# A change to a kernel

A Trainium2 kernel in raw Bass. Each change is traced through the code before it is run; then its result is given, and at the end why.

## The inputs

From the reference program:

~~~python
kernel_name = 'mk_decoder_preln_d1_seqx_r4_fae1e5'
~~~

The reference program's inputs, by name, type and shape:

~~~text
x: float32 [2, 1024, 256]
ctx_768: float32 [2, 154, 192]
L0_attn_Wq: float32 [256, 256]
L0_attn_bq: float32 [256]
L0_attn_Wk: float32 [256, 256]
L0_attn_bk: float32 [256]
L0_attn_Wv: float32 [256, 256]
L0_attn_bv: float32 [256]
L0_attn_Wo: float32 [256, 256]
L0_attn_bo: float32 [256]
L0_xattn_w_q: float32 [256, 1024]
L0_xattn_w_k: float32 [192, 1024]
L0_xattn_w_v: float32 [192, 1024]
L0_xattn_w_o: float32 [1024, 256]
L0_xattn_b_o: float32 [256]
L0_ffn_w_router: float32 [16, 256]
L0_ffn_gate_up_proj: float32 [16, 256, 1024]
L0_ffn_down_proj: float32 [16, 512, 256]
L0_ffn_w_gate: float32 [512, 256]
L0_ffn_w_up: float32 [512, 256]
L0_ffn_w_down: float32 [256, 512]
~~~

## The kernel

This version passes the check below. Parts that the changes do not touch are left out, as marked.

~~~python
from contextlib import ExitStack
import numpy as np
import concourse.bass as bass
from concourse import mybir
F32 = mybir.dt.float32
BF16 = mybir.dt.bfloat16
F32R = mybir.dt.float32r
U32 = mybir.dt.uint32
I32 = mybir.dt.int32
ALU = mybir.AluOpType
ACT = mybir.ActivationFunctionType
AX = mybir.AxisListType
P = 128
B, S, C = 2, 1024, 256
CB = 4
CT = CB * P
NCH = B * S // CT
FC = C // P
NBLK = B * S // P
EPS = 1e-5
NEG = -1.0e30
H, HD = 16, 16
GH = 4
NG = B * H // GH
VW = 32
SELF_SCALE = HD ** -0.5
Q_PART = (0, 0, 0, 1, 1, 2)
K_PART = (0, 1, 2, 0, 1, 0)
NPROD = len(Q_PART)
RUNS = ((0, 3), (3, 2), (5, 1))
KROWS = NPROD * HD
KROWS_M = KROWS + 3
QB = S // P
STEPS = [(qc, kb) for qc in range(S // CT) for kb in [*range(qc * CB, (qc + 1) * CB), *range(qc * CB)]]
NST = len(STEPS)
UNITS = [(h, qb) for h in range(GH) for qb in (0,1,2,3,4,5,6,7)]
NU = len(UNITS)
UNITS_AT = {2: 4, 3: 4, 4: 4, 5: 4, 6: 4, 7: 4, 8: 4, 9: 4}
UNIT_STEPS = list(UNITS_AT)
assert sum(UNITS_AT.values()) == NU
SPLIT_STEP = UNIT_STEPS[-1] + 1
TURN_STEP = (CB + 1, 1)
TURNS = NU + 3
P_SLOTS, S_SLOTS = 8, 3
XH, XD = 16, 64
SK, CD = 154, 192
CK = CD // 2
PAIRS = XH // 2
PK = 2 * SK
KC = 103
NKC = 3
XI = XH * XD
XSCALE = XD ** -0.5
XU = PAIRS * CB
T_LAG, PV_LAG = 3, 5
E, F = 16, 512
FF = F // P
WS = 4
NT = B * S // P + E - 1
NTT = NT + NT % 2
assert NT % 2 == 1 and NT % WS == WS - 1
def bcast_rows(v):
    return v.rearrange("(o n) -> o n", o=1).to_broadcast((P, v.shape[0]))
def build(nc, x, ctxT, wq, bq, wk, bk, wv, bv, wo, bo, wqx, wkx, wvx, wox, box, wr, wgu, wdn, wsg, wsu, wsd, out):
    parts_d = nc.dram_tensor("qk_parts", (3, 2, B, C, S), BF16, kind="Internal").ap()
    vx_d = nc.dram_tensor("cross_values", (B, SK, XI), F32, kind="Internal").ap()
    xg_d = nc.dram_tensor("expert_rows_in", (NT * P, C), F32, kind="Internal").ap()
    yg_d = nc.dram_tensor("expert_rows_out", (NT * P, C), F32, kind="Internal").ap()
    with ExitStack() as ctx:
        def sb(name, shape, dt=F32, where=ctx):
            return where.enter_context(nc.sbuf_tensor(name, shape, dt))
        def sem(name):
            return ctx.enter_context(nc.semaphore(name))
        x_all = sb("x_all", [P, NBLK, C])
        ident = sb("ident", [P, P])
# ... lines 76 to 78 left out
        before = sb("before", [P, P], BF16)
# ... lines 80 to 137 left out
                wsd_h, wsd_l = sb("wsd_h", [P, FF, C], F32R, late), sb("wsd_l", [P, FF, C], F32R, late)
                wr_hl = sb("wr_hl", [P, FC, 2 * E], F32R, late)
        with ExitStack() as moe:
            sgl = sb("sgl", [P, 2, CT], F32, moe)
            prod = sb("prod", [P, 2, CT], F32, moe)
            shT_h = sb("shT_h", [P, FF, CT], F32R, moe)
            shT_l = sb("shT_l", [P, FF, CT], F32R, moe)
            xnT_h = sb("xnT_h", [P, FC, B * S], F32R, moe)
            xnT_l = sb("xnT_l", [P, FC, B * S], F32R, moe)
            lgT = sb("lgT", [2 * E, B * S], F32, moe)
            lg_all = sb("lg_all", [P, NBLK, E], F32, moe)
            mx = sb("mx", [P, NBLK], F32, moe)
            emx = sb("emx", [P, NBLK], F32, moe)
# ... lines 151 to 160 left out
            ends = sb("ends", [P, E], F32, moe)
# ... lines 162 to 166 left out
            eotf = sb("eotf", [1, NTT], F32, moe)
            eot = sb("eot", [1, NTT], I32, moe)
            used = sb("used", [1, NTT], F32, moe)
            usedn = sb("usedn", [1, 2], F32, moe)
            filled = sb("filled", [1, 2], I32, moe)
            act_s = [sb(f"act{s}", [P, FF, P], F32, moe) for s in range(2)]
            hT = [sb(f"hT{s}", [P, FF, P], F32, moe) for s in range(2)]
            yo = [sb(f"yo{s}", [P, C], F32, moe) for s in range(2)]
            xgT = [sb(f"xgT{s}", [P, FC, P], F32, moe) for s in range(2)]
            xg = [sb(f"xg{s}", [P, C], F32, moe) for s in range(WS)]
            wgu_s = [sb(f"wgu{s}", [P, FC, 2 * F], F32, moe) for s in range(WS)]
            wdn_s = [sb(f"wdn{s}", [P, FF, C], F32, moe) for s in range(WS)]
        ps = ctx.enter_context(nc.psum_tensor("ps", [P, 8, 512], F32))
        passed_wait = {e: sem(f"passed_{e}") for e in ("dve", "pool", "pe")}
        def wait_apart(eng, name, which, value):
            eng.wait_ge(which, value)
            eng.sem_inc(passed_wait[name], 1)
        class Use:
            def __init__(self, n, slot):
                self.n, self.slot = n, slot
        def use_before(j):
            return Use(j, j % 2)
        def units_of(k):
            first = sum(n for kk, n in UNITS_AT.items() if kk < k)
            return range(first, first + UNITS_AT[k])
        def use_of(g, s, what, u=0, last=False):
            before_out = units_of(TURN_STEP[0])[-1] + 1
            j = {"unit": u + (u >= before_out), "out0": before_out, "max": NU + 1, "out1": NU + 2}[what]
            if last:
                j = {"out0": 0, "out1": 1}[what]
            return Use(g * TURNS + (NU + 1 + j), (NU + 1 + s * TURNS + j) % 2)
        MT_ALL = NU + 1 + (NG - 1) * TURNS + 2 + 2
        class Chain:
            def __init__(self, eng, name):
                self.eng, self.sem, self.base, self.n = eng, sem(name), 0, 0
            def add(self, ins):
                ins.then_inc(self.sem, 1)
                self.n += 1
            def wait(self):
                self.eng.wait_ge(self.sem, self.base + self.n)
            def wait_apart(self, name):
                wait_apart(self.eng, name, self.sem, self.base + self.n)
            def turn(self, i, per):
                self.start, self.per = self.base + self.n, per
                self.base, self.n = i * per + self.start, 0
            def turned(self, turns):
                assert self.n == self.per, (self.n, self.per)
                self.base, self.n = self.start + turns * self.per, 0
# ... lines 215 to 245 left out
        wox_done, x2_ready, xn3_ready, lg_ready = sem("wox_done"), sem("x2_ready"), sem("xn3_ready"), sem("lg_ready")
        mxl_ready, exp_ready, oh_ready, rank_ready, tno_ready = sem("mxl_ready"), sem("exp_ready"), sem("oh_ready"), sem("rank_ready"), sem("tno_ready")
        xs_ready, pos_ready, eot_ready, scattered = sem("xs_ready"), sem("pos_ready"), sem("eot_ready"), sem("scattered")
        gs_ready, us_ready, gs_silu, hs_ready, us_taken, ds_ready, ds_taken = (sem(n) for n in ("gs_ready", "us_ready", "gs_silu", "hs_ready", "us_taken", "ds_ready", "ds_taken"))
        w_in = [sem(f"w_in{s}") for s in range(WS)]
        xg_in = [sem(f"xg_in{s}") for s in range(WS)]
        te_ready, xgT_ready, ge_ready, ue_ready, silu_ready, he_ready, de_ready, yo_ready = (sem(n) for n in ("te_ready", "xgT_ready", "ge_ready", "ue_ready", "silu_ready", "he_ready", "de_ready", "yo_ready"))
        yo_out = [sem(f"yo_out{s}") for s in range(2)]
        gathered = [sem(f"gathered{n}") for n in range(4)]
        filled_ready = sem("filled_ready")
        out_ready, stored = sem("out_ready"), sem("stored")
        block = ctx.enter_context(nc.Block())
        @block.sync
        def _(sp):
            def rows(w):
                return w.rearrange("(t p) n -> p t n", p=P)
            def load_context_and_weights():
# ... lines 263 to 268 left out
                for n, b_ in enumerate((bq, bk)):
                    sp.dma_start(bqk[:, 2 * n:2 * n + 2], b_.rearrange("(t p) -> p t", p=P), allow_slow_non_contiguous=True).then_inc(in_qkv, 16)
                sp.dma_start(bv_s[:], bcast_rows(bv)).then_inc(in_qkv, 16)
                sp.dma_start(bo_s[:], bcast_rows(bo)).then_inc(in_rest, 16)
# ... lines 273 to 276 left out
                for t in range(NT):
                    sp.dma_start(xg_d[t * P:(t + 1) * P, :], zeros[:]).then_inc(zero_rows, 16)
                for t in range(E, NT):
                    sp.dma_start(yg_d[t * P:(t + 1) * P, :], zeros[:]).then_inc(zero_rows, 16)
            def store_parts(b, cc):
                c = b * 2 + cc
                for j, (ready, done) in enumerate(((hi_ready, hi_out), (mid_ready, mid_out), (lo_ready, lo_out))):
                    for qk in range(2):
                        dst = parts_d[j, qk, bass.ds(b, 1), :, bass.ds(cc * CT, CT)].rearrange("o (m p) t -> p (o m) t", p=P)
                        if qk == 0:
                            sp.wait_ge(ready, c + 1)
                        sp.dma_start(dst, qp[:, j, 2 * qk:2 * qk + 2, :]).then_inc(done, 16)
            def load_stacks(g, s):
                for part, st, qk in ((Q_PART, qst, 0), (K_PART, kst, 1)):
                    for j, n in RUNS:
                        if qk == 0:
                            src = parts_d[part[j]:part[j] + 1, qk].to_broadcast((n, B, C, S))
                        else:
                            src = parts_d[part[j]:part[j] + n, qk]
                        src = src.rearrange("a b (g d h) t -> a (b g) d (h t)", h=GH, d=HD)[:, bass.ds(g, 1)]
                        sp.dma_start(st[s][HD * j:HD * (j + n), :, :].rearrange("p h t -> p (h t)"),
                                     src.rearrange("a o d n -> a (o d) n")).then_inc(q_in[s], 16)
            def load_shift(g, s):
                sp.wait_ge(shift_ready, g + 1)
                for j in range(3):
                    sp.dma_start(qst[s][KROWS + j:KROWS + j + 1, :, :].rearrange("o h (b q) -> o (h b) q", q=P),
                                 nmp[:, j, :]).then_inc(shift_in[s], 16)
# ... lines 304 to 313 left out
            for done in (hi_out, mid_out, lo_out):
                sp.wait_ge(done, 32 * (NCH // 2 + 2))
            load_stacks(0, 0)
            store_parts(1, 1)
            load_stacks(1, 1)
            for done in (hi_out, mid_out, lo_out):
                sp.wait_ge(done, 32 * (NCH + 1))
            load_shift(0, 0)
            load_shift(1, 1)
# ... lines 323 to 335 left out
            with sp.Fori(0, B) as b:
# ... lines 337 to 339 left out
                for rows_, c, h, k0 in (((0, KC), 0, 0, 0), ((0, SK - KC), 1, 0, KC), ((SK - KC, KC), 1, 1, 0),
                                        ((0, SK - r), 2, 1, r)):
                    n = rows_[1] - rows_[0]
                    sp.dma_start(vx[rows_[0]:rows_[1], :, c, XD * h:XD * h + XD], src[k0:k0 + n, :, h, :]).then_inc(vx_in, 16)
                del r
            sp.wait_ge(eot_ready, 1)
            sp.wait_ge(scattered, 16 * NBLK)
            def load_tile(t, s):
                e = sp.value_load(eot[0:1, bass.ds(t, 1)], min_val=0, max_val=E - 1)
                row = sp.snap(t)
                sp.dma_start(xg[s][:], xg_d.rearrange("(t p) c -> t p c", p=P)[bass.ds(row, 1)].rearrange("o p c -> (o p) c")).then_inc(xg_in[s], 16)
                sp.dma_start(wgu_s[s][:], wgu[bass.ds(e, 1)].rearrange("o (t p) n -> p (o t) n", p=P)).then_inc(w_in[s], 16)
                sp.dma_start(wdn_s[s][:], wdn[bass.ds(e, 1)].rearrange("o (t p) n -> p (o t) n", p=P)).then_inc(w_in[s], 16)
            for s in range(WS):
                if s == WS - 1:
                    sp.wait_ge(ds_taken, NCH + 1)
                load_tile(s, s)
            with sp.Fori(1, NT // WS) as i:
                for s in range(WS):
                    sp.wait_ge(de_ready, i * WS + (s + 1 - WS))
                    load_tile(i * WS + s, s)
            for t in range(NT // WS * WS, NT):
                sp.wait_ge(de_ready, t + 1 - WS)
                load_tile(t, t % WS)
            for n in range(4):
                sp.wait_ge(out_ready, n + 1)
                sp.dma_start(out.rearrange("b (k p) c -> p (b k) c", p=P)[:, 4 * n:4 * n + 4, :], x_all[:, 4 * n:4 * n + 4, :]).then_inc(stored, 16)
            sp.wait_ge(stored, 64)
            for s in range(2):
                sp.wait_ge(yo_out[s], 16 * ((NT + 1 - s) // 2 + 1))
        @block.gpsimd
        def _(pool):
            chain = Chain(pool, "pool_chain")
            def do(ins):
                chain.add(ins)
                chain.wait()
            def tri(t, op, fill, base=0):
                return pool.affine_select(out=t[:], in_=t[:], compare_op=op, fill=fill, base=base,
                                          pattern=[[-1, P]], channel_multiplier=1)
            def powers(ready, done, turn):
                wait_apart(pool, "pool", ready, turn + 1)
                do(pool.tensor_scalar(vpe[:], mv[:, :, 1], EPS, None, ALU.add))
                pool.tensor_tensor(rstd[:], vpe[:], mhalf[:], ALU.pow).then_inc(done, 1)
            do(pool.memset(zeros[:], 0.0))
            pool.sem_inc(ready_zero, 1)
# ... lines 385 to 417 left out
            def copy_values(g, s):
                src = v_all[:].rearrange("p b g k n -> p (b g) k n")[:, bass.ds(g, 1)].rearrange("p o k (h d) -> p (o k) h d", h=GH)
                pool.tensor_copy(vp[s][:, :, :, 0:HD], src).then_inc(vp_ready[s], 1)
# ... lines 421 to 478 left out
        def _(act):
# ... lines 480 to 502 left out
            def exps(g, k):
                qc, kb = STEPS[k]
                n = (qc + 1) * CT - max(qc * CT, kb * P)
                act.wait_ge(pv_done, g * NST + (k + 1))
                for h in range(GH):
                    v = k * GH + h
                    act.wait_ge(s_ready, g * (NST * GH) + (v + 1))
                    act.activation(probs[:, v % P_SLOTS, 0:n], ps[:, 4 + v % S_SLOTS, 0:n], ACT.Exp, scale=SELF_SCALE).then_inc(p_ready, 1)
# ... lines 511 to 513 left out
            def copy_output(g, qc):
                act.wait_ge(pv_done, g * NST + ((CB, NST)[qc] + 2))
                act.copy(osb[:, qc, :], ps[:, 7, :]).then_inc(o_copied, 1)
            def steps_from_2(g):
                for k in range(2, NST):
                    exps(g, k)
                    if k == CB:
                        copy_output(g, 0)
# ... lines 522 to 540 left out
            with act.Fori(0, NCH) as c:
# ... lines 542 to 544 left out
                for u in range(XU + PV_LAG + 2):
# ... lines 546 to 561 left out
                    if w % CB == CB - 1 and w > 0 and w // CB % 2 == 0 and w // CB < PAIRS:
                        act.wait_ge(ox_ready, c * PAIRS + (w // CB + 1))
                        act.copy(qT[:, w // CB, :], ps[:, 2, :]).then_inc(ox_act, 1)
            def copy_turned(c):
                act.wait_ge(t3_ready, c + 1)
                act.copy(xnT_h[:, :, c * CT:(c + 1) * CT], ps[:, 4 + c % 2 * 2:6 + c % 2 * 2, :]).then_inc(xnT3_ready, 1)
            def silu_shared(c):
                for m in range(FF + 1):
                    if m < FF:
                        act.wait_ge(gs_ready, c * FF + (m + 1))
                        act.wait_ge(hs_ready, c * FF + (m + 1))
                        act.activation(sgl[:, m % 2, :], ps[:, (2, 6)[m % 2], :], ACT.Silu).then_inc(gs_silu, 1)
                    if m >= 1:
                        act.wait_ge(prod_ready, c * FF + m)
                        act.copy(shT_h[:, m - 1, :], prod[:, (m - 1) % 2, :]).then_inc(shh_ready, 1)
            for c in range(2):
                copy_turned(c)
# ... lines 579 to 581 left out
            for n in range(2):
                act.wait_ge(lgT_ready, 2 * n + 2)
                act.copy(lgT[:, 2 * n * CT:2 * (n + 1) * CT], ps[0:2 * E, 2 * n:2 * n + 2, :]).then_inc(lgT_taken, 1)
            silu_shared(1)
            act.wait_ge(mxl_ready, 1)
# ... lines 587 to 592 left out
            for s in range(2):
                act.sem_inc(yo_out[s], 16)
            act.wait_ge(zero_rows, 16 * (2 * NT - E))
            def put_rows(t, s, i1):
                act.wait_ge(de_ready, t + 1)
                act.wait_ge(yo_out[s], i1 * 16)
                act.copy(yo[s][:], ps[:, 6 + s, 0:C]).then_inc(yo_ready, 1)
                dst = yg_d.rearrange("(t p) c -> t p c", p=P)[bass.ds(t, 1)].rearrange("o p c -> (o p) c")
                act.wait_ge(yo_ready, t + 1)
                act.dma_start(dst, yo[s][:]).then_inc(yo_out[s], 16)
            def silu(t, s):
                act.wait_ge(ge_ready, t + 1)
                act.activation(act_s[s][:], ps[:, 2 + 2 * s, :].rearrange("p (f q) -> p f q", f=FF), ACT.Silu).then_inc(silu_ready, 1)
            silu(0, 0)
            with act.Fori(0, NT // 2) as i:
                silu(i * 2 + 1, 1)
                put_rows(i * 2, 0, i + 1)
                silu(i * 2 + 2, 0)
                put_rows(i * 2 + 1, 1, i + 1)
            put_rows(NT - 1, 0, NT // 2 + 1)
        @block.tensor
        def _(pe):
            def mm(out_, lhsT, rhs, start, stop):
                return pe.matmul(out_, lhsT, rhs, start=start, stop=stop, skip_group_check=True)
            pe.wait_ge(in_ctx, 48)
# ... lines 618 to 624 left out
            for n in range(8):
# ... lines 626 to 631 left out
                ins.then_inc(vc_ready, 1)
            def turn_rows(src, bank, done):
                for k in range(CB):
                    for f in range(FC):
                        ins = pe.transpose(ps[:, bank + f, k * P:(k + 1) * P], src(k, f), ident[:])
                ins.then_inc(done, 1)
            pe.wait_ge(ready_const, 1)
            pe.wait_ge(in_qkv, 96)
# ... lines 640 to 657 left out
            def max_unit(use, s, u):
                h, qb = UNITS[u]
                keys = (qb + 1) * P
                slot = 2 * use.slot
                pe.wait_ge(m_taken, use.n + 1)
                lhsT = qst[s][0:KROWS, h, qb * P:(qb + 1) * P]
                for k0 in range(0, keys, 512):
                    n = min(512, keys - k0)
                    mm(ps[:, slot + k0 // 512, 0:n], lhsT, kst[s][0:KROWS, h, k0:k0 + n], True, False)
                d = qb * P
                mm(ps[:, slot + d // 512, d % 512:d % 512 + P], identb[:], maskq[:], False, True).then_inc(m_ready, 1)
            def turn_max(use):
                pe.wait_ge(m_taken, use.n + 2)
                pe.transpose(ps[:, 2 * use.slot, 0:P], nmax[:], ident[:]).then_inc(m_ready, 1)
            def turn_output(use, g, qc):
                pe.wait_ge(o_copied, g * 2 + (qc + 2))
                pe.wait_ge(m_taken, use.n + 1)
                for k in range(CB):
                    ins = pe.transpose(ps[:, 2 * use.slot, k * P:(k + 1) * P], osb[:, qc, k * P:(k + 1) * P], ident[:])
                ins.then_inc(m_ready, 1)
# ... lines 678 to 691 left out
            def values(g, s, k):
                qc, kb = STEPS[k]
                q0 = max(qc * CT, kb * P)
                n = (qc + 1) * CT - q0
                if k in (0, CB):
                    pe.wait_ge(o_copied, g * 2 + (qc + 1))
                pe.wait_ge(p_ready, g * (NST * GH) + (k * GH + GH + S_SLOTS))
                for h in range(GH):
                    ins = mm(ps[VW * h:VW * h + VW, 7, q0 - qc * CT:CT], vp[s][:, kb, h, :], probs[:, (k * GH + h) % P_SLOTS, 0:n],
                             k in (0, CB), k in (CB - 1, NST - 1))
                ins.then_inc(pv_done, 1)
# ... lines 703 to 709 left out
            def first_steps(g, s, i1):
                pe.wait_ge(vp_ready[s], i1)
                pe.wait_ge(shift_in[s], i1 * 48)
                scores(g, s, 0)
# ... lines 714 to 719 left out
                        def some(h):
                            for u in units[len(units) * h // GH:len(units) * (h + 1) // GH]:
                                max_unit(use_of(g, s, "unit", u), 1 - s, u)
# ... lines 723 to 730 left out
            def turn_group(g, s, next_i1):
                steps_from_2(g, s, next_i1)
                first_steps(g + 1, 1 - s, next_i1)
                values(g, s, NST - 1)
                scores(g + 1, 1 - s, 1)
                turn_output(use_of(g, s, "out1"), g, 1)
                values(g + 1, 1 - s, 0)
# ... lines 738 to 750 left out
            def project(c):
                pe.wait_ge(yT_ready, c + 1)
                for k in range(CB):
                    for f in range(FC):
                        ins = mm(ps[:, 2 + c % 2 * 2 + k // 2, k % 2 * C:(k % 2 + 1) * C], yT[c % 2][:, f, k * P:(k + 1) * P], wo_s[:, f, :], f == 0, f == FC - 1)
                ins.then_inc(wo_done, 1)
            def turn_normed(c):
                pe.wait_ge(xn2_ready, c + 1)
                if c >= 1:
                    pe.wait_ge(xnT2_ready, c)
                turn_rows(lambda k, f: xn_all[:, c * CB + k, f * P:(f + 1) * P], 6, t2_ready)
# ... lines 762 to 818 left out
            def turn_for_moe(c):
                pe.wait_ge(xn3_ready, c + 1)
                if c >= 2:
                    pe.wait_ge(xnT3l_ready, c - 1)
                turn_rows(lambda k, f: xn_all[:, c * CB + k, f * P:(f + 1) * P], 4 + c % 2 * 2, t3_ready)
            def shared_expert(c):
                xh = xnT_h[:, :, bass.ds(c * CT, CT)]
                xl = xnT_l[:, :, bass.ds(c * CT, CT)]
                def by_parts(out_, parts, start, stop):
                    for n, (a, b_) in enumerate(parts):
                        ins = mm(out_, a, b_, start and n == 0, stop and n == 2)
                    return ins
                for m in range(FF):
                    pe.wait_ge(gs_silu, c * FF + (m + 1))
                    for f in range(FC):
                        wh, wl = wsg_h[:, f, m * P:(m + 1) * P], wsg_l[:, f, m * P:(m + 1) * P]
                        ins = by_parts(ps[:, (2, 6)[m % 2], :], ((wh, xh[:, f, :]), (wh, xl[:, f, :]), (wl, xh[:, f, :])), f == 0, f == FC - 1)
                    ins.then_inc(gs_ready, 1)
                    pe.wait_ge(us_taken, c * FF + (m + 1))
                    for f in range(FC):
                        wh, wl = wsu_h[:, f, m * P:(m + 1) * P], wsu_l[:, f, m * P:(m + 1) * P]
                        ins = by_parts(ps[:, (3, 7)[m % 2], :], ((wh, xh[:, f, :]), (wh, xl[:, f, :]), (wl, xh[:, f, :])), f == 0, f == FC - 1)
                    ins.then_inc(us_ready, 1)
                pe.wait_ge(ds_taken, c + 1)
                for m in range(FF):
                    pe.wait_ge(shl_ready, c * FF + (m + 1))
                    for k in range(CB):
                        h, l = (t[:, m, k * P:(k + 1) * P] for t in (shT_h, shT_l))
                        ins = by_parts(ps[:, 4 + k // 2, k % 2 * C:(k % 2 + 1) * C],
                                       ((h, wsd_h[:, m, :]), (h, wsd_l[:, m, :]), (l, wsd_h[:, m, :])),
                                       m == 0 and k % 2 == 0, m == FF - 1)
                ins.then_inc(ds_ready, 1)
# ... lines 851 to 854 left out
            shared_expert(0)
            pe.wait_ge(ds_taken, 2)
            for c in range(2, NCH):
                turn_for_moe(c)
# ... lines 859 to 878 left out
            ins.then_inc(rank_ready, 1)
            with pe.Fori(2, NCH) as c:
                shared_expert(c)
            def turn_tile(t, s, i1):
                pe.wait_ge(xg_in[s], i1 * 16)
                for f in range(FC):
                    ins = pe.transpose(ps[:, s % 2, f * P:(f + 1) * P], xg[s][:, f * P:(f + 1) * P], ident[:])
                ins.then_inc(te_ready, 1)
            def gate_up(t, s, i1):
                pe.wait_ge(w_in[s], i1 * 32)
                pe.wait_ge(xgT_ready, t + 1)
                for half, done in ((0, ge_ready), (1, ue_ready)):
                    for m in range(FF):
                        for f in range(FC):
                            ins = mm(ps[:, 2 + 2 * (s % 2) + half, m * P:(m + 1) * P], wgu_s[s][:, f, half * F + m * P:half * F + (m + 1) * P],
                                     xgT[s % 2][:, f, :], f == 0, f == FC - 1)
                    ins.then_inc(done, 1)
            def down(t, s):
                pe.wait_ge(he_ready, t + 1)
                for m in range(FF):
                    ins = mm(ps[:, 6 + s % 2, 0:C], hT[s % 2][:, m, :], wdn_s[s][:, m, :], m == 0, m == FF - 1)
                ins.then_inc(de_ready, 1)
            pe.wait_ge(ds_taken, NCH + 1)
            turn_tile(0, 0, 1)
            gate_up(0, 0, 1)
            turn_tile(1, 1, 1)
            def tile(t, s, i):
                gate_up(t + 1, (s + 1) % WS, i + 1 + (s + 1) // WS)
                down(t, s)
                turn_tile(t + 2, (s + 2) % WS, i + 1 + (s + 2) // WS)
            with pe.Fori(0, NT // WS) as i:
                for s in range(WS):
                    tile(i * WS + s, s, i)
            for t in range(NT // WS * WS, NT):
                if t + 1 < NT:
                    gate_up(t + 1, (t + 1) % WS, (t + 1) // WS + 1)
                down(t, t % WS)
                if t + 2 < NT:
                    turn_tile(t + 2, (t + 2) % WS, (t + 2) // WS + 1)
        @block.vector
        def _(dve):
            chain = Chain(dve, "dve_chain")
            def do(ins):
                chain.add(ins)
                chain.wait()
            def norm(block_of, out_of, var, rst, done, turn):
                for k in range(CB):
                    ins = dve.bn_stats(stats[:, k, :], block_of(k))
# ... lines 927 to 932 left out
                for k in range(CB):
                    for o in out_of(k):
                        ins = dve.tensor_scalar(o, block_of(k), mv[:, k, 0:1], rstd[:, k:k + 1], ALU.subtract, ALU.mult)
                ins.then_inc(done, 1)
            dve.sem_inc(v_taken, 1)
            dve.sem_inc(qf_free, 1)
# ... lines 939 to 977 left out
            def take_max(use, u):
                h, qb = UNITS[u]
                keys = (qb + 1) * P
                slot = 2 * use.slot
                dve.wait_ge(m_ready, use.n + 1)
                dve.tensor_reduce(nmax[:, h * QB + qb:h * QB + qb + 1], ps[:, slot:slot + 2, :].rearrange("p a n -> p (a n)")[:, 0:keys], AX.X, ALU.max,
                                  negate=True).then_inc(m_taken, 1)
            def split_max(use):
                dve.wait_ge(m_ready, use.n + 1)
                t = ps[0:NU, 2 * use.slot, 0:P]
                do(dve.tensor_copy(nmp[:, 0, :], t))
                dve.tensor_tensor(nmr[:], t, nmp[:, 0, :], ALU.subtract).then_inc(m_taken, 1)
                dve.wait_ge(m_taken, use.n + 3)
                do(dve.tensor_copy(nmp[:, 1, :], nmr[:]))
                dve.tensor_tensor(nmp[:, 2, :], nmr[:], nmp[:, 1, :], ALU.subtract).then_inc(shift_ready, 1)
            def take_output(use, i, s, qc):
                dve.wait_ge(m_ready, use.n + 1)
                o = ps[:, 2 * use.slot, :].rearrange("p (k h w) -> p k h w", k=CB, h=GH)
                do(dve.reciprocal(rsum[:, qc], o[:, :, :, HD:HD + 1]))
                dst = y_tok[:, bass.ds(i, 1), qc * CB:(qc + 1) * CB, s * GH * HD:(s + 1) * GH * HD].rearrange("p o k (h d) -> p (o k) h d", h=GH)
                dve.tensor_tensor(dst, o[:, :, :, 0:HD], rsum[:, qc].to_broadcast((P, CB, GH, HD)), ALU.mult).then_inc(m_taken, 1)
            def steps_from_2(i, s, lookahead):
                g = i * 2 + s
                for k in range(2, NST):
                    if lookahead and k in UNIT_STEPS:
                        for u in units_of(k):
                            take_max(use_of(g, s, "unit", u), u)
                    if lookahead and k == SPLIT_STEP:
                        split_max(use_of(g, s, "max"))
                    if k == TURN_STEP[0]:
                        take_output(use_of(g, s, "out0", last=not lookahead), i, s, 0)
# ... lines 1009 to 1031 left out
                def rows(k):
                    return x_all[:, bass.ds(c * CB + k, 1), :].rearrange("p o c -> p (o c)")
# ... lines 1034 to 1070 left out
            def gate_shared(c):
                for m in range(FF + 1):
                    if m < FF:
                        if m >= 2:
                            dve.wait_ge(shl_ready, c * FF + (m - 1))
                        dve.wait_ge(gs_silu, c * FF + (m + 3))
                        dve.wait_ge(us_ready, c * FF + (m + 1))
                        dve.tensor_tensor(prod[:, m % 2, :], sgl[:, m % 2, :], ps[:, (3, 7)[m % 2], :], ALU.mult).then_inc(us_taken, 1)
                        dve.wait_ge(us_taken, c * FF + (m + 3))
                        dve.sem_inc(hs_ready, 1)
                        dve.sem_inc(prod_ready, 1)
                    if m >= 1:
                        dve.wait_ge(shh_ready, c * FF + m)
                        dve.tensor_tensor(shT_l[:, m - 1, :], prod[:, (m - 1) % 2, :], shT_h[:, m - 1, :].bitcast(F32), ALU.subtract).then_inc(shl_ready, 1)
                dve.wait_ge(ds_ready, c + 1)
                xc = x_all[:, bass.ds(c * CB, CB), :]
                do(dve.tensor_tensor(xc, xc, ps[:, 4:6, :].rearrange("p a (k c) -> p (a k) c", k=2), ALU.add))
                dve.sem_inc(ds_taken, 1)
            def turned_low(c):
                dve.wait_ge(xnT3_ready, c + 1)
                dve.tensor_tensor(xnT_l[:, :, c * CT:(c + 1) * CT], ps[:, 4 + c % 2 * 2:6 + c % 2 * 2, :],
                                  xnT_h[:, :, c * CT:(c + 1) * CT].bitcast(F32), ALU.subtract).then_inc(xnT3l_ready, 1)
            turned_low(0)
            turned_low(1)
# ... lines 1095 to 1103 left out
            def per_block(t):
                return t[:].rearrange("p (k o) -> p k o", o=1).to_broadcast(shape)
            def per_expert(t):
                return t[:].rearrange("p (o e) -> p o e", o=1).to_broadcast(shape)
# ... lines 1108 to 1124 left out
                                 tno[:].rearrange("p (t o) -> p t o", o=1).to_broadcast((1, NTT, E)), ALU.is_le))
            do(dve.tensor_reduce(eotf[:], passed[:], AX.X, ALU.add))
            do(dve.tensor_scalar(eotf[:], eotf[:], float(E - 1), None, ALU.min))
            dve.tensor_copy(eot[:], eotf[:]).then_inc(eot_ready, 1)
            do(dve.tensor_tensor(base_t[:], ends[:], tiles[:], ALU.subtract))
            do(dve.tensor_scalar(base_t[:], base_t[:], float(P), None, ALU.mult))
            do(dve.tensor_tensor(cand[:], ps[:, 0, 0:NBLK * E].rearrange("p (k e) -> p k e", e=E), per_expert(base_t), ALU.add))
# ... lines 1132 to 1139 left out
                chain.turn(i, 1)
                gate_shared(i + 2)
            chain.turned(NCH - 2)
            def take_rows(t, s):
                dve.wait_ge(te_ready, t + 1)
                dve.tensor_copy(xgT[s][:], ps[:, s, 0:C].rearrange("p (f q) -> p f q", f=FC)).then_inc(xgT_ready, 1)
            def gated(t, s):
                dve.wait_ge(silu_ready, t + 1)
                dve.wait_ge(ue_ready, t + 1)
                dve.tensor_tensor(hT[s][:], act_s[s][:], ps[:, 3 + 2 * s, :].rearrange("p (f q) -> p f q", f=FF), ALU.mult).then_inc(he_ready, 1)
            take_rows(0, 0)
            gated(0, 0)
            take_rows(1, 1)
            with dve.Fori(0, NT // 2 - 1) as i:
                gated(i * 2 + 1, 1)
                take_rows(i * 2 + 2, 0)
                gated(i * 2 + 2, 0)
                take_rows(i * 2 + 3, 1)
            gated(NT - 2, 1)
            take_rows(NT - 1, 0)
            gated(NT - 1, 0)
_OUT = ("out_dram", (B, S, C))
def kernel(**inputs):
    import concourse.bacc as bacc
    from concourse.bass_utils import run_bass_kernel_spmd
    def a(name):
        return np.asarray(inputs[name])
    def by_group(w):
        return w.reshape(-1, H // GH, GH, HD).swapaxes(-1, -2).reshape(w.shape)
    arrays = {
        "x": a("x"), "ctxT": a("ctx_768").transpose(2, 0, 1).reshape(CD, B * SK),
        "wq": by_group(a("L0_attn_Wq")), "bq": by_group(a("L0_attn_bq")),
        "wk": by_group(a("L0_attn_Wk")), "bk": by_group(a("L0_attn_bk")),
        "wv": a("L0_attn_Wv"), "bv": a("L0_attn_bv"), "wo": a("L0_attn_Wo"), "bo": a("L0_attn_bo"),
        "wqx": a("L0_xattn_w_q"), "wkx": a("L0_xattn_w_k"), "wvx": a("L0_xattn_w_v"), "wox": a("L0_xattn_w_o"), "box": a("L0_xattn_b_o"),
        "wr": a("L0_ffn_w_router").T, "wgu": a("L0_ffn_gate_up_proj"), "wdn": a("L0_ffn_down_proj"),
        "wsg": a("L0_ffn_w_gate").T, "wsu": a("L0_ffn_w_up").T, "wsd": a("L0_ffn_w_down").T,
    }
    arrays = {k: np.ascontiguousarray(v) for k, v in arrays.items()}
    nc = bacc.Bacc("TRN2", target_bir_lowering=False, num_devices=1)
    aps = {k: nc.dram_tensor(k + "_dram", v.shape, mybir.dt.from_np(v.dtype), kind="ExternalInput").ap() for k, v in arrays.items()}
    out = nc.dram_tensor(_OUT[0], _OUT[1], F32, kind="ExternalOutput").ap()
    build(nc, **aps, out=out)
    r = run_bass_kernel_spmd(nc, [{k + "_dram": v for k, v in arrays.items()}], core_ids=[0])
    return np.asarray(r.results[0][_OUT[0]])
~~~

## The check

Each version is built for the chip and then run in the instruction-level simulator with its race detector on. The run must end, and the outputs must be finite and agree with the reference within bounds. A version can fail by a data race, a semaphore race, a deadlock, NaN or inf, wrong values, a read of memory that it has not written, or a refusal by the build. The simulator fills memory that was never written with NaN and refuses most reads of bytes that still belong to an earlier tile.

## Change 1, to the kernel above

~~~diff
--- before.py
+++ after.py
@@ -138,13 +138,6 @@
                 wsd_h, wsd_l = sb("wsd_h", [P, FF, C], F32R, late), sb("wsd_l", [P, FF, C], F32R, late)
                 wr_hl = sb("wr_hl", [P, FC, 2 * E], F32R, late)
         with ExitStack() as moe:
-            sgl = sb("sgl", [P, 2, CT], F32, moe)
-            prod = sb("prod", [P, 2, CT], F32, moe)
-            shT_h = sb("shT_h", [P, FF, CT], F32R, moe)
-            shT_l = sb("shT_l", [P, FF, CT], F32R, moe)
-            xnT_h = sb("xnT_h", [P, FC, B * S], F32R, moe)
-            xnT_l = sb("xnT_l", [P, FC, B * S], F32R, moe)
-            lgT = sb("lgT", [2 * E, B * S], F32, moe)
             lg_all = sb("lg_all", [P, NBLK, E], F32, moe)
             mx = sb("mx", [P, NBLK], F32, moe)
             emx = sb("emx", [P, NBLK], F32, moe)
@@ -169,15 +162,31 @@
             used = sb("used", [1, NTT], F32, moe)
             usedn = sb("usedn", [1, 2], F32, moe)
             filled = sb("filled", [1, 2], I32, moe)
-            act_s = [sb(f"act{s}", [P, FF, P], F32, moe) for s in range(2)]
-            hT = [sb(f"hT{s}", [P, FF, P], F32, moe) for s in range(2)]
-            yo = [sb(f"yo{s}", [P, C], F32, moe) for s in range(2)]
-            xgT = [sb(f"xgT{s}", [P, FC, P], F32, moe) for s in range(2)]
+            slotf = sb("slotf", [1, NTT], F32, moe)
+            slot = sb("slot", [1, NTT], I32, moe)
+            freed = sb("freed", [1, E], I32, moe)
             xg = [sb(f"xg{s}", [P, C], F32, moe) for s in range(WS)]
-            wgu_s = [sb(f"wgu{s}", [P, FC, 2 * F], F32, moe) for s in range(WS)]
-            wdn_s = [sb(f"wdn{s}", [P, FF, C], F32, moe) for s in range(WS)]
+            wgu_s = sb("wgu", [P, WS, FC, 2 * F], F32, moe)
+            wdn_s = sb("wdn", [P, WS, FF, C], F32, moe)
+            with ExitStack() as shared:
+                xnT_h = sb("xnT_h", [P, FC, B * S], F32R, shared)
+                xnT_l = sb("xnT_l", [P, FC, B * S], F32R, shared)
+                sgl = sb("sgl", [P, 2, CT], F32, shared)
+                prod = sb("prod", [P, 2, CT], F32, shared)
+                shT_h = sb("shT_h", [P, FF, CT], F32R, shared)
+                shT_l = sb("shT_l", [P, FF, CT], F32R, shared)
+                lgT = sb("lgT", [2 * E, B * S], F32, shared)
+            with ExitStack() as tile_bufs:
+                wgu_h = [sb(f"wgu_h{s}", [P, FC, 2 * F], F32R, tile_bufs) for s in range(2)]
+                wgu_l = [sb(f"wgu_l{s}", [P, FC, 2 * F], F32R, tile_bufs) for s in range(2)]
+                xgT_h = [sb(f"xgT_h{s}", [P, FC, P], F32R, tile_bufs) for s in range(2)]
+                xgT_l = [sb(f"xgT_l{s}", [P, FC, P], F32R, tile_bufs) for s in range(2)]
+                act_s = [sb(f"act{s}", [P, F], F32, tile_bufs) for s in range(2)]
+                h_tok = [sb(f"h{s}", [P, F], F32, tile_bufs) for s in range(2)]
+                hT = [sb(f"hT{s}", [P, FF, P], F32, tile_bufs) for s in range(2)]
+                yo = [sb(f"yo{s}", [P, C], F32, tile_bufs) for s in range(2)]
         ps = ctx.enter_context(nc.psum_tensor("ps", [P, 8, 512], F32))
-        passed_wait = {e: sem(f"passed_{e}") for e in ("dve", "pool", "pe")}
+        passed_wait = {e: sem(f"passed_{e}") for e in ("dve", "pool", "pe", "act", "sp")}
         def wait_apart(eng, name, which, value):
             eng.wait_ge(which, value)
             eng.sem_inc(passed_wait[name], 1)
@@ -249,11 +258,19 @@
         gs_ready, us_ready, gs_silu, hs_ready, us_taken, ds_ready, ds_taken = (sem(n) for n in ("gs_ready", "us_ready", "gs_silu", "hs_ready", "us_taken", "ds_ready", "ds_taken"))
         w_in = [sem(f"w_in{s}") for s in range(WS)]
         xg_in = [sem(f"xg_in{s}") for s in range(WS)]
-        te_ready, xgT_ready, ge_ready, ue_ready, silu_ready, he_ready, de_ready, yo_ready = (sem(n) for n in ("te_ready", "xgT_ready", "ge_ready", "ue_ready", "silu_ready", "he_ready", "de_ready", "yo_ready"))
+        w_here = sem("w_here")
+        wh_ready, wl_ready = sem("wh_ready"), sem("wl_ready")
+        te_ready, xh_ready, xl_ready, ge_ready, ue_ready = (sem(n) for n in ("te_ready", "xh_ready", "xl_ready", "ge_ready", "ue_ready"))
+        silu_ready, he_ready, th_ready, hT_ready, de_ready, yo_ready = (sem(n) for n in ("silu_ready", "he_ready", "th_ready", "hT_ready", "de_ready", "yo_ready"))
         yo_out = [sem(f"yo_out{s}") for s in range(2)]
         gathered = [sem(f"gathered{n}") for n in range(4)]
         filled_ready = sem("filled_ready")
         out_ready, stored = sem("out_ready"), sem("stored")
+        def ahead(i, s, d):
+            return i * WS + (s + d), (s + d) % WS, i + (s + d) // WS, i * (WS // 2) + (s + d) // 2
+        def load_rows(eng, t, slot_):
+            src = xg_d.rearrange("(t p) c -> t p c", p=P)[bass.ds(t, 1)].rearrange("o p c -> (o p) c")
+            eng.dma_start(xg[slot_][:], src).then_inc(xg_in[slot_], 16)
         block = ctx.enter_context(nc.Block())
         @block.sync
         def _(sp):
@@ -342,25 +359,28 @@
                     n = rows_[1] - rows_[0]
                     sp.dma_start(vx[rows_[0]:rows_[1], :, c, XD * h:XD * h + XD], src[k0:k0 + n, :, h, :]).then_inc(vx_in, 16)
                 del r
+            def load_expert(e, s):
+                sp.dma_start(wgu_s[:, s], wgu[bass.ds(e, 1)].rearrange("o (t p) n -> p (o t) n", p=P)).then_inc(w_in[s], 16)
+                sp.dma_start(wdn_s[:, s], wdn[bass.ds(e, 1)].rearrange("o (t p) n -> p (o t) n", p=P)).then_inc(w_in[s], 16)
+            sp.wait_ge(wox_done, NCH)
+            for s in range(WS):
+                load_expert(s, s)
             sp.wait_ge(eot_ready, 1)
             sp.wait_ge(scattered, 16 * NBLK)
-            def load_tile(t, s):
-                e = sp.value_load(eot[0:1, bass.ds(t, 1)], min_val=0, max_val=E - 1)
-                row = sp.snap(t)
-                sp.dma_start(xg[s][:], xg_d.rearrange("(t p) c -> t p c", p=P)[bass.ds(row, 1)].rearrange("o p c -> (o p) c")).then_inc(xg_in[s], 16)
-                sp.dma_start(wgu_s[s][:], wgu[bass.ds(e, 1)].rearrange("o (t p) n -> p (o t) n", p=P)).then_inc(w_in[s], 16)
-                sp.dma_start(wdn_s[s][:], wdn[bass.ds(e, 1)].rearrange("o (t p) n -> p (o t) n", p=P)).then_inc(w_in[s], 16)
-            for s in range(WS):
-                if s == WS - 1:
-                    sp.wait_ge(ds_taken, NCH + 1)
-                load_tile(s, s)
-            with sp.Fori(1, NT // WS) as i:
+            for t in range(WS):
+                load_rows(sp, t, t)
+            sp.wait_ge(w_in[0], 32)
+            sp.sem_inc(w_here, 1)
+            with sp.Fori(1, E // WS) as i:
                 for s in range(WS):
-                    sp.wait_ge(de_ready, i * WS + (s + 1 - WS))
-                    load_tile(i * WS + s, s)
-            for t in range(NT // WS * WS, NT):
-                sp.wait_ge(de_ready, t + 1 - WS)
-                load_tile(t, t % WS)
+                    wait_apart(sp, "sp", w_in[(s + 1) % WS], (i + (s + 1) // WS) * 32)
+                    sp.sem_inc(w_here, 1)
+                    done = sp.value_load(freed[0:1, bass.ds(i * WS + (s - WS), 1)], min_val=1, max_val=NT + 1)
+                    wait_apart(sp, "sp", de_ready, done)
+                    load_expert(i * WS + s, s)
+            for s in range(1, WS):
+                sp.wait_ge(w_in[s], 32 * (E // WS))
+                sp.sem_inc(w_here, 1)
             for n in range(4):
                 sp.wait_ge(out_ready, n + 1)
                 sp.dma_start(out.rearrange("b (k p) c -> p (b k) c", p=P)[:, 4 * n:4 * n + 4, :], x_all[:, 4 * n:4 * n + 4, :]).then_inc(stored, 16)
@@ -593,23 +613,63 @@
             for s in range(2):
                 act.sem_inc(yo_out[s], 16)
             act.wait_ge(zero_rows, 16 * (2 * NT - E))
-            def put_rows(t, s, i1):
-                act.wait_ge(de_ready, t + 1)
-                act.wait_ge(yo_out[s], i1 * 16)
-                act.copy(yo[s][:], ps[:, 6 + s, 0:C]).then_inc(yo_ready, 1)
+            def part_high(i, s, d):
+                t, _, _, _ = ahead(i, s, d)
+                p = (s + d) % 2
+                e1 = act.value_load(eot[0:1, bass.ds(t, 1)], min_val=0, max_val=E - 1)
+                at = act.value_load(slot[0:1, bass.ds(t, 1)], min_val=0, max_val=WS - 1)
+                wait_apart(act, "act", w_here, e1 + 1)
+                if not (isinstance(t, int) and t < 2):
+                    act.wait_ge(ue_ready, t - 1)
+                act.copy(wgu_h[p][:], wgu_s[:, bass.ds(at, 1)].rearrange("p o f n -> p (o f) n")).then_inc(wh_ready, 1)
+            def rows_high(i, s, d):
+                t, _, _, _ = ahead(i, s, d)
+                act.wait_ge(te_ready, t + 1)
+                act.copy(xgT_h[(s + d) % 2][:], ps[:, 0, 0:C].rearrange("p (f q) -> p f q", f=FC)).then_inc(xh_ready, 1)
+            def silu(i, s, d):
+                t, _, _, _ = ahead(i, s, d)
+                p = (s + d) % 2
+                act.wait_ge(ge_ready, t + 1)
+                act.activation(act_s[p][:], ps[:, 2 + 2 * p, :], ACT.Silu).then_inc(silu_ready, 1)
+            def take_turned(i, s):
+                t, _, _, _ = ahead(i, s, 0)
+                act.wait_ge(th_ready, t + 1)
+                act.copy(hT[s % 2][:], ps[:, 1, :].rearrange("p (f q) -> p f q", f=FF)).then_inc(hT_ready, 1)
+            def put_rows(i, s, d):
+                t, _, _, used_before = ahead(i, s, d)
+                p = (s + d) % 2
+                act.wait_ge(de_ready, t + 2)
+                act.wait_ge(yo_out[p], (used_before + 1) * 16)
+                act.copy(yo[p][:], ps[:, 6 + p, 0:C]).then_inc(yo_ready, 1)
                 dst = yg_d.rearrange("(t p) c -> t p c", p=P)[bass.ds(t, 1)].rearrange("o p c -> (o p) c")
                 act.wait_ge(yo_ready, t + 1)
-                act.dma_start(dst, yo[s][:]).then_inc(yo_out[s], 16)
-            def silu(t, s):
-                act.wait_ge(ge_ready, t + 1)
-                act.activation(act_s[s][:], ps[:, 2 + 2 * s, :].rearrange("p (f q) -> p f q", f=FF), ACT.Silu).then_inc(silu_ready, 1)
-            silu(0, 0)
-            with act.Fori(0, NT // 2) as i:
-                silu(i * 2 + 1, 1)
-                put_rows(i * 2, 0, i + 1)
-                silu(i * 2 + 2, 0)
-                put_rows(i * 2 + 1, 1, i + 1)
-            put_rows(NT - 1, 0, NT // 2 + 1)
+                act.dma_start(dst, yo[p][:]).then_inc(yo_out[p], 16)
+            act.wait_ge(ds_taken, NCH + 1)
+            act.wait_ge(eot_ready, 1)
+            part_high(0, 0, 0)
+            rows_high(0, 0, 0)
+            part_high(0, 0, 1)
+            silu(0, 0, 0)
+            rows_high(0, 0, 1)
+            part_high(0, 0, 2)
+            def act_tile(i, s, left=NT):
+                take_turned(i, s)
+                if left > 1:
+                    silu(i, s, 1)
+                if left > 2:
+                    rows_high(i, s, 2)
+                if left > 3:
+                    part_high(i, s, 3)
+                put_rows(i, s, 0)
+                if left > WS:
+                    t, slot_, _, _ = ahead(i, s, WS)
+                    act.wait_ge(te_ready, t + (1 - WS))
+                    load_rows(act, t, slot_)
+            with act.Fori(0, NT // WS - 1) as i:
+                for s in range(WS):
+                    act_tile(i, s)
+            for t in range((NT // WS - 1) * WS, NT):
+                act_tile(t // WS, t % WS, left=NT - t)
         @block.tensor
         def _(pe):
             def mm(out_, lhsT, rhs, start, stop):
@@ -879,42 +939,56 @@
             ins.then_inc(rank_ready, 1)
             with pe.Fori(2, NCH) as c:
                 shared_expert(c)
-            def turn_tile(t, s, i1):
-                pe.wait_ge(xg_in[s], i1 * 16)
+            def turn_tile(i, s, d):
+                _, slot_, before_, _ = ahead(i, s, d)
+                pe.wait_ge(xg_in[slot_], before_ * 16 + 16)
                 for f in range(FC):
-                    ins = pe.transpose(ps[:, s % 2, f * P:(f + 1) * P], xg[s][:, f * P:(f + 1) * P], ident[:])
+                    ins = pe.transpose(ps[:, 0, f * P:(f + 1) * P], xg[slot_][:, f * P:(f + 1) * P], ident[:])
                 ins.then_inc(te_ready, 1)
-            def gate_up(t, s, i1):
-                pe.wait_ge(w_in[s], i1 * 32)
-                pe.wait_ge(xgT_ready, t + 1)
+            def gate_up(i, s, d):
+                t, _, _, _ = ahead(i, s, d)
+                p = (s + d) % 2
+                pe.wait_ge(wl_ready, t + 1)
+                pe.wait_ge(xl_ready, t + 1)
                 for half, done in ((0, ge_ready), (1, ue_ready)):
-                    for m in range(FF):
-                        for f in range(FC):
-                            ins = mm(ps[:, 2 + 2 * (s % 2) + half, m * P:(m + 1) * P], wgu_s[s][:, f, half * F + m * P:half * F + (m + 1) * P],
-                                     xgT[s % 2][:, f, :], f == 0, f == FC - 1)
+                    cols = slice(half * F, (half + 1) * F)
+                    for f in range(FC):
+                        xh, xl, wh, wl = xgT_h[p][:, f, :], xgT_l[p][:, f, :], wgu_h[p][:, f, cols], wgu_l[p][:, f, cols]
+                        for n, (a, b_) in enumerate(((xh, wh), (xh, wl), (xl, wh))):
+                            ins = mm(ps[:, 2 + 2 * p + half, :], a, b_, f == 0 and n == 0, f == FC - 1 and n == 2)
                     ins.then_inc(done, 1)
-            def down(t, s):
+            def turn_hidden(i, s):
+                t, _, _, _ = ahead(i, s, 0)
                 pe.wait_ge(he_ready, t + 1)
                 for m in range(FF):
-                    ins = mm(ps[:, 6 + s % 2, 0:C], hT[s % 2][:, m, :], wdn_s[s][:, m, :], m == 0, m == FF - 1)
+                    ins = pe.transpose(ps[:, 1, m * P:(m + 1) * P], h_tok[s % 2][:, m * P:(m + 1) * P], ident[:])
+                ins.then_inc(th_ready, 1)
+            def down(i, s):
+                t, _, _, _ = ahead(i, s, 0)
+                at = pe.value_load(slot[0:1, bass.ds(t, 1)], min_val=0, max_val=WS - 1)
+                pe.wait_ge(hT_ready, t + 1)
+                for m in range(FF):
+                    w = wdn_s[:, bass.ds(at, 1), m, :].rearrange("p o c -> p (o c)")
+                    ins = mm(ps[:, 6 + s % 2, 0:C], hT[s % 2][:, m, :], w, m == 0, m == FF - 1)
                 ins.then_inc(de_ready, 1)
+            pe.sem_inc(de_ready, 1)
             pe.wait_ge(ds_taken, NCH + 1)
+            pe.wait_ge(eot_ready, 1)
+            turn_tile(0, 0, 0)
+            gate_up(0, 0, 0)
             turn_tile(0, 0, 1)
-            gate_up(0, 0, 1)
-            turn_tile(1, 1, 1)
-            def tile(t, s, i):
-                gate_up(t + 1, (s + 1) % WS, i + 1 + (s + 1) // WS)
-                down(t, s)
-                turn_tile(t + 2, (s + 2) % WS, i + 1 + (s + 2) // WS)
-            with pe.Fori(0, NT // WS) as i:
+            def tile(i, s, left=NT):
+                turn_hidden(i, s)
+                if left > 1:
+                    gate_up(i, s, 1)
+                if left > 2:
+                    turn_tile(i, s, 2)
+                down(i, s)
+            with pe.Fori(0, NT // WS - 1) as i:
                 for s in range(WS):
-                    tile(i * WS + s, s, i)
-            for t in range(NT // WS * WS, NT):
-                if t + 1 < NT:
-                    gate_up(t + 1, (t + 1) % WS, (t + 1) // WS + 1)
-                down(t, t % WS)
-                if t + 2 < NT:
-                    turn_tile(t + 2, (t + 2) % WS, (t + 2) // WS + 1)
+                    tile(i, s)
+            for t in range((NT // WS - 1) * WS, NT):
+                tile(t // WS, t % WS, left=NT - t)
         @block.vector
         def _(dve):
             chain = Chain(dve, "dve_chain")
@@ -1125,7 +1199,13 @@
                                  tno[:].rearrange("p (t o) -> p t o", o=1).to_broadcast((1, NTT, E)), ALU.is_le))
             do(dve.tensor_reduce(eotf[:], passed[:], AX.X, ALU.add))
             do(dve.tensor_scalar(eotf[:], eotf[:], float(E - 1), None, ALU.min))
-            dve.tensor_copy(eot[:], eotf[:]).then_inc(eot_ready, 1)
+            do(dve.tensor_copy(eot[:], eotf[:]))
+            do(dve.tensor_copy(slotf[:], eotf[:]))
+            for n in range(WS, E, WS):
+                do(dve.tensor_scalar(used[:], eotf[:], float(n), float(WS), ALU.is_ge, ALU.mult))
+                do(dve.tensor_tensor(slotf[:], slotf[:], used[:], ALU.subtract))
+            do(dve.tensor_copy(slot[:], slotf[:]))
+            dve.tensor_scalar(freed[:], ends[0:1, :], 1.0, None, ALU.add).then_inc(eot_ready, 1)
             do(dve.tensor_tensor(base_t[:], ends[:], tiles[:], ALU.subtract))
             do(dve.tensor_scalar(base_t[:], base_t[:], float(P), None, ALU.mult))
             do(dve.tensor_tensor(cand[:], ps[:, 0, 0:NBLK * E].rearrange("p (k e) -> p k e", e=E), per_expert(base_t), ALU.add))
@@ -1140,24 +1220,43 @@
                 chain.turn(i, 1)
                 gate_shared(i + 2)
             chain.turned(NCH - 2)
-            def take_rows(t, s):
-                dve.wait_ge(te_ready, t + 1)
-                dve.tensor_copy(xgT[s][:], ps[:, s, 0:C].rearrange("p (f q) -> p f q", f=FC)).then_inc(xgT_ready, 1)
-            def gated(t, s):
+            def part_low(i, s, d):
+                t, _, _, _ = ahead(i, s, d)
+                p = (s + d) % 2
+                at = dve.value_load(slot[0:1, bass.ds(t, 1)], min_val=0, max_val=WS - 1)
+                wait_apart(dve, "dve", wh_ready, t + 1)
+                dve.tensor_tensor(wgu_l[p][:], wgu_s[:, bass.ds(at, 1)].rearrange("p o f n -> p (o f) n"), wgu_h[p][:].bitcast(F32),
+                                  ALU.subtract).then_inc(wl_ready, 1)
+            def rows_low(i, s, d):
+                t, _, _, _ = ahead(i, s, d)
+                p = (s + d) % 2
+                dve.wait_ge(xh_ready, t + 1)
+                dve.tensor_tensor(xgT_l[p][:], ps[:, 0, 0:C].rearrange("p (f q) -> p f q", f=FC), xgT_h[p][:].bitcast(F32),
+                                  ALU.subtract).then_inc(xl_ready, 1)
+            def gated(i, s, d):
+                t, _, _, _ = ahead(i, s, d)
+                p = (s + d) % 2
                 dve.wait_ge(silu_ready, t + 1)
                 dve.wait_ge(ue_ready, t + 1)
-                dve.tensor_tensor(hT[s][:], act_s[s][:], ps[:, 3 + 2 * s, :].rearrange("p (f q) -> p f q", f=FF), ALU.mult).then_inc(he_ready, 1)
-            take_rows(0, 0)
-            gated(0, 0)
-            take_rows(1, 1)
-            with dve.Fori(0, NT // 2 - 1) as i:
-                gated(i * 2 + 1, 1)
-                take_rows(i * 2 + 2, 0)
-                gated(i * 2 + 2, 0)
-                take_rows(i * 2 + 3, 1)
-            gated(NT - 2, 1)
-            take_rows(NT - 1, 0)
-            gated(NT - 1, 0)
+                dve.tensor_tensor(h_tok[p][:], act_s[p][:], ps[:, 3 + 2 * p, :], ALU.mult).then_inc(he_ready, 1)
+            part_low(0, 0, 0)
+            rows_low(0, 0, 0)
+            part_low(0, 0, 1)
+            gated(0, 0, 0)
+            rows_low(0, 0, 1)
+            part_low(0, 0, 2)
+            def dve_tile(i, s, left=NT):
+                if left > 1:
+                    gated(i, s, 1)
+                if left > 2:
+                    rows_low(i, s, 2)
+                if left > 3:
+                    part_low(i, s, 3)
+            with dve.Fori(0, NT // WS - 1) as i:
+                for s in range(WS):
+                    dve_tile(i, s)
+            for t in range((NT // WS - 1) * WS, NT):
+                dve_tile(t // WS, t % WS, left=NT - t)
 _OUT = ("out_dram", (B, S, C))
 def kernel(**inputs):
     import concourse.bacc as bacc
~~~

### Trace

1. Hunks in order.
- Allocation: the shared-expert buffers move into a nested `shared` stack, and `tile_bufs` reuses those bytes. `wgu_s` and `wdn_s` become single tensors with WS=4 slots. `slotf`, `slot`, `freed` are new. `passed_wait` gains act and sp.
- Semaphores: `w_here`, `wh_ready`, `wl_ready`, `xh_ready`, `xl_ready`, `th_ready`, `hT_ready` are added; `ahead` and `load_rows` are new.
- SP: weights are loaded once per expert (16 experts, slot e%4), gated by `freed` and `de_ready`, and announced by `w_here`.
- ACT: high parts, turned rows, silu, hidden copy, put_rows and xg refills.
- PE: rows turn in bank 0, hidden turns in bank 1, three-part gate/up in banks 2-5, down in banks 6-7; one extra `de_ready` increment.
- DVE: computes `slot` and `freed`, then low parts and gating.

2. Constants. NT = 16+15 = 31, NTT = 32, E//WS = 4, NT//WS = 7. Loops run i=0..5 (tiles 0..23), and the tails cover 24..30. `ahead(i, s, d)` gives t=4i+s+d, slot (s+d)%4, and earlier uses i+(s+d)//4 and 2i+(s+d)//2. For tile 30, i=7, s=2: t=30, slot 2. The indices agree.

3. Space. Shared takes 16+16+4+4+8+8+8 = 64 KiB; tile_bufs takes 16+16+2+2+4+4+4+2 = 50 KiB. The old moe total was 128 KiB plus small tensors; the new one is 4+32+16+64 = 116 KiB plus them and 320 bytes. It shrinks.

4. Do tile_bufs overwrite live shared buffers? ACT waits `act.wait_ge(ds_taken, NCH + 1)` before `part_high(0, 0, 0)`, and PE has the same wait. DVE's first `wgu_l` write follows `wh_ready`. `ds_taken` follows `ds_ready`, which follows the PE reads. This closes.

5. Does the early weight load after `sp.wait_ge(wox_done, NCH)` hit live bytes? The aliased earlier allocations are in left-out lines, so this remains unresolved and no fault is claimed.

6. `eot`, `slot`, `freed`: `eot` and `slot` are each written through `do`, and `freed` increments `eot_ready` last. SP, ACT and PE wait `eot_ready` before any value_load. DVE's own read of `slot` follows the chain wait. `freed[e]` = ends[e]+1 lies in 1..32, within max NT+1. `slot` is eot minus 4 for each of the thresholds 4, 8, 12 reached, so 0..3. This holds.

7. PSUM bank 0: `turn_tile` for tile 2 follows `gate_up` for tile 1, which waits `xl_ready` ≥ 2, so rows_high and rows_low of tile 1 have finished. Bank 1: `turn_hidden` of t+1 follows `down(t)`, which waits `hT_ready` t+1. Both are ordered. For `wgu_h[p]`, `act.wait_ge(ue_ready, t - 1)` holds tile t until gate_up of t-2 is done; `wgu_l[p]` inherits that through `wh_ready`.

8. `w_in`: SP waits 32 on slot 1 before the second load into slot 1, and so on. At i=1, s=3 the wait is `w_in[0]` ≥ 64, which is expert 4. At i=3, s=3 it is 128, expert 12. The tail adds 13, 14, 15. `w_here` ends at 16, with experts announced in order.

9. When is each announcement made? SP first makes `w_here`=1. At j=4 (i=1, s=0) it waits `w_in[1]`, makes `w_here`=2, then runs `wait_apart(sp, "sp", de_ready, done)` with done = ends[0]+1, then loads expert 4. Only at j=5 does it wait `w_in[2]` and make `w_here`=3. So expert 2, although loaded at the start, is not announced until all tiles of expert 0 are finished. In general `w_here` = e+1 comes at j=e+3, after the j=e+2 wait on `freed[e-2]`: `de_ready` ≥ ends[e-2]+1, for e ≥ 2.

10. Can that be satisfied while ACT looks ahead? `act_tile(t)` issues take_turned(t), silu(t+1), rows_high(t+2), then `part_high(i, s, 3)`, which waits `w_here` ≥ e1+1 for the expert of tile t+3. ACT is strict FIFO in the Trainium skill's VectorE/ScalarE queue statement (PSUM page), and the blocked wait holds everything behind it. While it is blocked, PE can run down(t), since `hT_ready` is t+1. It can then run turn_hidden(t+1) and gate_up(t+2), but down(t+1) waits `hT_ready` ≥ t+2, given by take_turned(t+1), behind the blocked wait. So `de_ready` stops at 1+(t+1) = t+2.

11. Let f=t+3 be the first tile of expert e. The announcement needs ends[e-2]+1 ≤ f-1, thus ends[e-2] ≤ f-2. With f = ends[e-1], expert e-1 must own at least 2 tiles. The prologue agrees: `part_high(0, 0, 2)` stands before any take_turned, where `de_ready` is only the initial 1.

12. Concrete case: experts 0, 1, 2 own one tile each. Tile 2 has e1=2, so ACT waits `w_here` ≥ 3. SP waits `de_ready` ≥ freed[0] = 2. PE's down(0) waits `hT_ready` ≥ 1. ACT's take_turned(0) is behind the `w_here` wait. This is a cycle of ACT, SP and PE.

13. Does the drawn routing avoid it? NT = B*S/P + E-1 and one row per token: 2048 rows over 16 experts, mean 128 a head. Two tiles need more than 128 rows. To avoid the cycle, experts 1..14 that precede a used expert would each need at least 129 rows, 1806 rows in all. An empty e-1 is worse: ends[e-2] = f. Heavy skew does not help either: clamping gives unused tiles expert 15, so `w_here`=16 is needed and n14 must be ≥ 2. A routing with every middle expert above the mean is not plausible for drawn inputs.

14. Other engines meanwhile: DVE waits `wh_ready`, SP never reaches the output stores, and nothing else increments `hT_ready` or `w_here`. No other path releases the cycle.

15. Weighing. The cycle in steps 9-13 follows from program order on ACT and SP and does not depend on timing, only on some expert owning fewer than two tiles, which is near certain. The early load in step 5 is a possible earlier race, but rests on unseen aliases. The forecast is that the run reaches the expert tiles and hangs with ACT on `w_here`, SP on `de_ready` and PE on `hT_ready`.

Verdict before the run: it deadlocks (chance of passing: 5 in 100).

### Result

The version deadlocked.

~~~text
DeadlockException: Deadlock detected!
simulate(): machine quiescent with 5 timeline(s) still parked — deadlock:
  Core 0: PE waits for ACT, ACT waits for SP, SP waits for PE.
  The program has branches, so an instruction said to be still to come may never run.
  Core 0: PE is stuck at I-7967 (FusedRegOps, just before kernel.py:676): hT_ready (Sem223) is 6 and must be >= 7. ACT I-1809 (TensorCopy, kernel.py:637) adds 1 on each pass of its loop, and ACT is stuck in that loop at I-1910; 10 more instructions would add to it.
  Core 0: ACT is stuck at I-1910 (EventSemaphore, just before kernel.py:624): w_here (Sem212) is 4 and must be >= 5. SP I-316 (EventSemaphore, just before kernel.py:378) adds 1 on each pass of its loop, and SP is stuck in that loop at I-397; 6 more instructions would add to it.
  Core 0: SP is stuck at I-397 (EventSemaphore, just before kernel.py:363): de_ready (Sem224) is 7 and must be >= 8. PE I-5402 (Matmult, kernel.py:676) adds 1 on each pass of its loop, and PE is stuck in that loop at I-7967; 10 more instructions would add to it.
  Core 0: PL is stuck at I-772 (EventSemaphore, just before kernel.py:488): yo_out0 (Sem226) is 64 and must be >= 208. ACT I-1868 (DMACopy, kernel.py:646) adds 16 on each pass of its loop, and ACT is stuck in that loop at I-1910; 5 more instructions would add to it.
  Core 0: DVE is stuck at I-7640 (EventSemaphore, just before kernel.py:1228): wh_ready (Sem213) is 8 and must be >= 9. ACT I-1847 (TensorCopy, kernel.py:624) adds 1 on each pass of its loop, and ACT is stuck in that loop at I-1910; 7 more instructions would add to it.
~~~

## Trying a fix

Steps 9 to 11 found it, at tile 8: expert 3 owns only tile 7. ACT needs `w_here` 5 (is 4), SP needs `de_ready` 8 (is 7), PE needs `hT_ready` 7 (is 6). Repair: announce expert j-1 before the `freed` wait for expert j.

~~~diff
--- before.py
+++ after.py
@@ -370,16 +370,16 @@
             for t in range(WS):
                 load_rows(sp, t, t)
-            sp.wait_ge(w_in[0], 32)
-            sp.sem_inc(w_here, 1)
+            for s in range(WS - 1):
+                sp.wait_ge(w_in[s], 32)
+                sp.sem_inc(w_here, 1)
             with sp.Fori(1, E // WS) as i:
                 for s in range(WS):
-                    wait_apart(sp, "sp", w_in[(s + 1) % WS], (i + (s + 1) // WS) * 32)
+                    wait_apart(sp, "sp", w_in[(s + WS - 1) % WS], (i + (s + WS - 1) // WS) * 32)
                     sp.sem_inc(w_here, 1)
                     done = sp.value_load(freed[0:1, bass.ds(i * WS + (s - WS), 1)], min_val=1, max_val=NT + 1)
                     wait_apart(sp, "sp", de_ready, done)
                     load_expert(i * WS + s, s)
-            for s in range(1, WS):
-                sp.wait_ge(w_in[s], 32 * (E // WS))
-                sp.sem_inc(w_here, 1)
+            sp.wait_ge(w_in[WS - 1], 32 * (E // WS))
+            sp.sem_inc(w_here, 1)
             for n in range(4):
                 sp.wait_ge(out_ready, n + 1)
~~~

Announcements number 3 + 12 + 1 = 16, still in expert order, each after its own `w_in` count and before that slot is reloaded. SP now blocks ACT only if three consecutive experts together own fewer than two tiles, which 2048 drawn rows make unlikely. No space is added. The remaining risk is a fault that the hang hid: the later tiles, the tail and the final values have not yet been reached. Chance of passing: 85 in 100.

The patched version passed the check.

The run confirms the repair for this drawn routing: all 31 tiles, the tail and the outputs pass, though the patched version was not run on a chip. It cures the cycle seen, and experts e-3 to e-1 with fewer than two tiles together could still stall expert e. It gives up an overlap, since in the loop expert j-1's weights must land before expert j's load is issued. No part of change 1 was run without the rest of it.

## Why change 1 failed

The decisive rule comes from the code: a semaphore wait blocks every later instruction of its in-order stream, so an announcement must not stand behind a free wait that needs work which the consumer does only after that announcement. Before the change there was no announcement: PE waited on `w_in` itself, and from tile 4 on SP loaded each tile's weights behind that slot's own `de_ready` count.

A chip would hang too: the cycle is in the code's waits, whatever the timing.

The trace in hindsight. The forecast was right. Steps 9 to 11 decided it: with t=5, f=8, e=4 the condition is ends[2] ≤ 6, and the run's ends[2] is 7.

Step 9 overreaches with "In general `w_here` = e+1 comes at j=e+3": the loop ends at j=15, so experts 13, 14 and 15 are announced in the tail, after `freed[11]`. Hence step 13's "n14 must be ≥ 2" is false: experts 12 to 14 need two tiles together. Its "experts 1..14" should be 1 to 12, and 1806 becomes 1548 rows. Its "Heavy skew does not help either" is also too strong: with every row on expert 13, `freed` is 1 for experts 0 to 11, and the initial `de_ready` of 1 meets every free wait. Step 15's "some expert owning fewer than two tiles" is too wide as well, since one tile for expert 0 or expert 15 makes no cycle by itself.

Step 12's case was hypothetical; the run hung later. Step 13's routing was a guess, now settled for these inputs. Step 5 rested on left-out lines; the patched version has the same early load and passed the simulator.

To carry over. When a prefetch loop announces a loaded buffer and also waits for a slot to be freed, work out which free wait precedes each announcement, and compare it with how far the consumer looks ahead when an expert owns one tile or none.
